# A change to a kernel

A Trainium2 kernel in raw Bass. Each change is traced through the code before it is run; then its result is given, and at the end why.

## The inputs

From the reference program:

~~~python
kernel_name = 'mk_xattn_seq_d4_seqx_r8_bc9e06'
~~~

The reference program's inputs, by name, type and shape:

~~~text
x: float32 [32, 64, 256]
ctx_2048: float32 [32, 64, 256]
mask_1x1xSxS2_fc1: float32 [1, 1, 64, 64]
mask_Bx1xSxS2_ff1: float32 [32, 1, 64, 64]
L0_xattn_w_qk: float32 [64, 64]
L0_xattn_w_v: float32 [64, 64]
L0_xattn_b_v: float32 [64]
L0_xattn_w_t: float32 [64, 64]
L0_xattn_b_t: float32 [64]
L1_xattn_ln1_s: float32 [256]
L1_xattn_ln1_b: float32 [256]
L1_xattn_w_qkv: float32 [256, 768]
L1_xattn_b_qkv: float32 [768]
L1_xattn_w_ao: float32 [256, 256]
L1_xattn_b_ao: float32 [256]
L1_xattn_ln2_s: float32 [256]
L1_xattn_ln2_b: float32 [256]
L1_xattn_w_q: float32 [256, 256]
L1_xattn_b_q: float32 [256]
L1_xattn_w_kv: float32 [256, 512]
L1_xattn_b_kv: float32 [512]
L1_xattn_w_co: float32 [256, 256]
L1_xattn_b_co: float32 [256]
L1_xattn_ln3_s: float32 [256]
L1_xattn_ln3_b: float32 [256]
L1_xattn_w1: float32 [256, 1024]
L1_xattn_b1: float32 [1024]
L1_xattn_w2: float32 [1024, 256]
L1_xattn_b2: float32 [256]
L2_xattn_ln1_s: float32 [256]
L2_xattn_ln1_b: float32 [256]
L2_xattn_w_qkv: float32 [256, 768]
L2_xattn_b_qkv: float32 [768]
L2_xattn_w_ao: float32 [256, 256]
L2_xattn_b_ao: float32 [256]
L2_xattn_ln2_s: float32 [256]
L2_xattn_ln2_b: float32 [256]
L2_xattn_w_q: float32 [256, 256]
L2_xattn_b_q: float32 [256]
L2_xattn_w_kv: float32 [256, 512]
L2_xattn_b_kv: float32 [512]
L2_xattn_w_co: float32 [256, 256]
L2_xattn_b_co: float32 [256]
L2_xattn_ln3_s: float32 [256]
L2_xattn_ln3_b: float32 [256]
L2_xattn_w1: float32 [256, 1024]
L2_xattn_b1: float32 [1024]
L2_xattn_w2: float32 [1024, 256]
L2_xattn_b2: float32 [256]
L3_xattn_ln1_w: float32 [256]
L3_xattn_ln1_b: float32 [256]
L3_xattn_ln2_w: float32 [256]
L3_xattn_ln2_b: float32 [256]
L3_xattn_maa_x: float32 [256]
L3_xattn_maa_w1: float32 [256, 160]
L3_xattn_maa_w2: float32 [5, 32, 256]
L3_xattn_maa_stack: float32 [5, 256]
L3_xattn_time_decay: float32 [256]
L3_xattn_decay_w1: float32 [256, 64]
L3_xattn_decay_w2: float32 [64, 256]
L3_xattn_faaaa: float32 [32, 8]
L3_xattn_Wr: float32 [256, 256]
L3_xattn_Wk: float32 [256, 256]
L3_xattn_Wv: float32 [256, 256]
L3_xattn_Wg: float32 [256, 256]
L3_xattn_Wo: float32 [256, 256]
L3_xattn_gn_w: float32 [256]
L3_xattn_gn_b: float32 [256]
L3_xattn_ffn_maa_k: float32 [256]
L3_xattn_ffn_maa_r: float32 [256]
L3_xattn_ffn_Wk: float32 [256, 256]
L3_xattn_ffn_Wr: float32 [256, 256]
L3_xattn_ffn_Wv: float32 [256, 256]
~~~

## The kernel

This version passes the check below. Parts that the changes do not touch are left out, as marked.

~~~python
from contextlib import ExitStack
import numpy as np
import concourse.bass as bass
from concourse import mybir
F32 = mybir.dt.float32
ALU = mybir.AluOpType
ACT = mybir.ActivationFunctionType
AX = mybir.AxisListType.X
P = 128
B, S, D = 32, 64, 256
T = B * S
NP = 4
GT = NP * P
GB = GT // S
# ... lines 15 to 29 left out
NMAA, RMAA, RDEC = 5, 32, 64
SETS = {"first": 3, "middle": 3, "last": 4}
# ... lines 32 to 40 left out
WL, WL_SETS, WL_COLS = packed(first=(("qk", 2 * D), ("v", D)), middle=(("ao", D), ("k2", D), ("v2", D), ("q2", D)),
                              last=(("co", D), ("w1", DFF)))
VL, VL_SETS, VL_COLS = packed(first=(("ln1_s", 2), ("ln1_b", 2), ("bq", 4), ("bk", 2)),
                              middle=(("ln2_s", 2), ("ln2_b", 2), ("bq2", 4), ("bk2", 2)),
                              last=(("ln3_s", 2), ("ln3_b", 2), ("b1", NJ)))
RL, RL_SETS, RL_COLS = packed(first=(("bv", D),), middle=(("bao", D), ("bv2", D), ("bco", D)), last=(("b2", D),))
# ... lines 47 to 56 left out
def build(nc, io):
    ctx = ExitStack()
    with ctx:
        def sb(name, *shape):
            return ctx.enter_context(nc.sbuf_tensor(name, [P, *shape], F32))
        ps = ctx.enter_context(nc.psum_tensor("ps", [P, 8, 512], F32))
        x_mid = nc.dram_tensor("x_mid", [T, D], F32, kind="Internal").ap()
        sem = lambda n: ctx.enter_context(nc.semaphore(n))
# ... lines 65 to 70 left out
        area = sb("area", max(sum(map(size, sizes_b.values())), sum(map(size, sizes_c.values()))))
        weights = {"ident": sb("ident", P)}
# ... lines 73 to 104 left out
def phase_a(nc, io, ps, w, x_mid, ld_b, ld_set):
    ctx = ExitStack()
    with ctx:
# ... lines 108 to 123 left out
        t_ps, gate_ok, keep_ok, out_ok = sem("t_ps"), sem("gate_ok"), sem("keep_ok"), sem("out_ok")
# ... lines 125 to 130 left out
        def _(sp):
# ... lines 132 to 140 left out
            with sp.Fori(0, NG - 1) as it:
# ... lines 142 to 145 left out
                sp.wait_ge(out_ok, NP * it + NP)
# ... lines 147 to 149 left out
            sp.wait_ge(out_ok, NP * NG)
# ... lines 151 to 153 left out
        def _(pool):
            pool.dma_start(w["ident"][:, :], io["ident"]).then_inc(ld_b, 16)
# ... lines 156 to 158 left out
            with pool.Fori(0, NG) as it:
                pool.wait_ge(out_free, it + 1)
                for p in range(NP):
                    pool.wait_ge(gate_ok, NP * it + p + 1)
                    pool.tensor_tensor(x_out[:, p, :], x_keep[:, p, :], gate[:, p % 2, :], ALU.add).then_inc(out_ok, 1)
# ... lines 164 to 222 left out
        def _(act):
            act.wait_ge(ld_w, 16 * 3)
            with act.Fori(0, NG) as it:
# ... lines 226 to 230 left out
                def exps(p):
# ... lines 232 to 234 left out
                    for i in range(4):
                        a = act.activation(att[:, p % 2, i, :], ps[:, EN + 2 * (p % 2) + i // 2, (i % 2) * D:(i % 2 + 1) * D],
                                           ACT.Exp, bias=neg_max[:, p, i:i + 1], accum_out=row_sum[:, p, i:i + 1])
                    a.then_inc(exp_ok, 1)
                def relu(p):
                    act.wait_ge(t_ps, NP * it + p + 1)
                    if p >= 2:
                        act.wait_ge(out_ok, NP * it + p - 1)
                    act.activation(gate[:, p % 2, :], ps[:, TPS, 0:D], ACT.Relu, bias=bt[:, 0:1]).then_inc(gate_ok, 1)
# ... lines 244 to 257 left out
        def _(dve):
            dve.wait_ge(ld_w, 16 * 3)
            with dve.Fori(0, NG) as it:
# ... lines 261 to 265 left out
                def values(p):
                    dve.wait_ge(xv_ps, NP * it + p + 1)
                    dve.tensor_tensor(xv_b[:, p % 2, :].rearrange("q (j c) -> q j c", j=2),
                                      ps[:, XV, 0:D].rearrange("q (j c) -> q j c", j=2),
                                      bv[:, :].unsqueeze(1).broadcast_to([P, 2, P]), ALU.add).then_inc(xvb_ok, 1)
# ... lines 271 to 293 left out
                values(0)
                for p in range(NP):
                    row_max(p)
                    scale_values(p)
                    if p + 1 < NP:
                        values(p + 1)
# ... lines 300 to 302 left out
def phase_b(nc, io, ps, w, x_mid, ld_b, ld_c, ld_set):
    ctx = ExitStack()
    with ctx:
# ... lines 306 to 315 left out
        bn, mv, var, rstd, xc = sb("bn", NP, 6), sb("mv", NP, 2), sb("var", NP), sb("rstd", NP), sb("xc", NP, D)
        minus_half, gate_mark = sb("minus_half", NP), sb("gate_mark", 1)
        hT = sb("hT", NC, GT)
        qM = [w["self_q"], sb("cross_q", NC, GB, 2, S)]
# ... lines 320 to 331 left out
        q_ps, q_ok, k_ps, k_low_ok, k_high_ok, v_ps, v_ok = (sems(2, n) for n in ("q_ps", "q_ok", "k_ps", "k_low_ok", "k_high_ok", "v_ps", "v_ok"))
        bn_ok, mv_ok, var_ok, rstd_ok, xc_ok = (sems(2, n) for n in ("bn_ok", "mv_ok", "var_ok", "rstd_ok", "xc_ok"))
        ln_ps, h_ok, bias_ok = sems(3, "ln_ps"), sems(3, "h_ok"), sems(3, "bias_ok")
# ... lines 335 to 338 left out
        m_ps, out_ok = sem("m_ps"), sem("out_ok")
# ... lines 340 to 342 left out
        def weight(n, c, a=0, b=None):
            lo, hi = WL[n]
            return w["wl"][:, c, lo + a:hi if b is None else lo + b]
        def vec(n, i, f=slice(0, P)):
            return w["vl"][f, VL[n][0] + i:VL[n][0] + i + 1]
# ... lines 348 to 351 left out
        def after(engine, semaphore, count):
            if not (isinstance(count, int) and count == 0):
                engine.wait_ge(semaphore, count)
        SC, PT, CX, YB = 0, 2, 4, 6
        CT, OUT = CX, CX + 1
        block = ctx.enter_context(nc.Block())
        @block.sync
        def _(sp):
# ... lines 360 to 364 left out
            def load_mask(n, src):
                sp.wait_ge(cmask_ok, 2 * n)
                for par in range(2):
                    sp.dma_start(raw_mask[par * S:(par + 1) * S, :, :], src).then_inc(ld_mask, 16)
# ... lines 369 to 371 left out
            def store(n, dst):
                sp.wait_ge(out_ok, NP * n + 2 * NP)
# ... lines 374 to 384 left out
            for par in range(2):
                sp.dma_start(raw_mask[par * S:(par + 1) * S, :, :], mask_rows[0]).then_inc(ld_mask, 16)
# ... lines 387 to 398 left out
            sp.wait_ge(q_ok[0], 4 * NG)
            sp.wait_ge(v_ok[0], 2 * NG)
            reload("first")
            load_x(n + 2, rows[0])
            store(n, rows[n])
            mark_ready("first", 1)
# ... lines 405 to 407 left out
            sp.wait_ge(q_ok[1], 4 * NG)
            sp.wait_ge(v_ok[1], 2 * NG)
# ... lines 410 to 430 left out
        def _(pool):
            pool.wait_ge(smask_ok, 2)
            pool.wait_ge(zero_ok, N_ZERO)
            def add_bias(ln, n, p):
                if ln < 2:
                    pool.wait_ge(xc_ok[ln], NP * n + p + 1 if ln == 0 else tile(0, n, p) + 1)
                    x = (x_in, x_cur)[ln]
                    pool.tensor_tensor(x[:, p, :], x[:, p, :], row(("bao", "bco")[ln]), ALU.add).then_inc(bias_ok[ln], 1)
                else:
                    pool.wait_ge(res_ok, tile(1, n, p) + 1)
                    pool.wait_ge(out_ok, NP * n + NP)
                    pool.tensor_tensor(x_mlp[:, p, :], x_cur[:, p, :], row("b2"), ALU.add).then_inc(bias_ok[ln], 1)
# ... lines 443 to 460 left out
            def cross(n, nxt):
# ... lines 462 to 464 left out
                if nxt is not None:
                    pool.wait_ge(ready["middle"], nxt + 1)
                for p in range(NP):
# ... lines 468 to 473 left out
                    if nxt is not None:
                        if p >= 2:
                            add_mask(0, nxt, p - 2)
                        add_bias(0, nxt, p)
                if nxt is None:
# ... lines 479 to 482 left out
            def self_attention(n, last):
                if last is None:
# ... lines 485 to 489 left out
                cubes = ((), (0, 1), (2, 3, 4), (5, 6)) if last is not None else ((),) * NP
                for p in range(NP):
                    if p >= 1:
                        inv_std(0, n, p - 1)
                    elif last is not None:
                        inv_std(1, last, NP - 1)
                    if p + 2 < NP:
                        add_mask(0, n, p + 2)
                    if p == 0 and last is not None:
                        add_bias(2, last, NP - 1)
                    for j in cubes[p][:1]:
                        cube(last, j)
                    if p >= 1:
                        add_bias(1, n, p - 1)
                    for j in cubes[p][1:]:
                        cube(last, j)
                if last is not None:
                    cube(last, NJ - 1)
                inv_std(0, n, NP - 1)
                add_bias(1, n, NP - 1)
            inv_std_first(0)
            self_attention(0, None)
            with pool.Fori(0, TURNS - 1) as it:
                inv_std_first(it + 1)
                cross(it, it + 1)
                self_attention(it + 1, it)
            cross(TURNS - 1, None)
        @block.tensor
# ... lines 518 to 526 stand in the diff
                for b in range(GB // 2):
                    t = (half * GB // 2 + b) * S
                    for odd in range(2):
                        for k in range(NC):
# ... lines 531 to 544 stand in the diff
                    pe.wait_ge(h_ok[0], 2 * n + 2)
                    pe.wait_ge(ready["first"], n + 1)
                project_T("qk", hT, c, q_ps[0])
            def keys_1(n, c):
                pe.wait_ge(q_ok[0], 4 * n + 2 * c + 2)
                project_T("qk", hT, c, k_ps[0], first=D)
            def values_1(n, half):
                pe.wait_ge((k_low_ok, k_high_ok)[half][0], n + 1)
                project_v("v", hT, half, v_ps[0])
            def keys_2(n, c, last):
                if c == 0:
                    pe.wait_ge(ld_enc, 16 * n + 16)
                    pe.wait_ge(ready["middle"], n + 1)
                if last is None:
                    pe.wait_ge(v_ok[0], 2 * n + c + 1)
# ... lines 560 to 578 stand in the diff
                    pe.wait_ge(k_low_ok[a], n + 1)
                    pe.wait_ge(k_high_ok[a], n + 1)
                after(pe, mul_ok, tile(a, n, p))
                for b in range(2):
                    for c in range(NC):
                        mm = pe.matmul(ps[:, SC + b, c * D:(c + 1) * D], qM[a][:, c, 2 * p + b, :, :].rearrange("f h q -> f (h q)"),
                                       kB[a][:, c, 2 * p + b, :, :].rearrange("f r k -> f (r k)"), start=True, stop=True)
                mm.then_inc(sc_ps, 1)
            def probs_T(a, n, p):
                pe.wait_ge(exp_ok, tile(a, n, p) + 1)
                for b in range(2):
                    for i in range(NPP):
                        mm = pe.transpose(ps[:, PT + b, i * P:(i + 1) * P],
                                          sc[:, p % 2, b, 2 * i:2 * i + 2, :].rearrange("q i k -> q (i k)"), w["ident"][:, :])
                    mm.then_inc(pT_ps, 1)
            def times_v(a, n, p):
                if p == 0:
                    pe.wait_ge(v_ok[a], 2 * n + 2)
                pe.wait_ge(pT_ok, 2 * tile(a, n, p) + 2)
                after(pe, c_ok, tile(a, n, p))
                after(pe, res_ok, tile(a, n, p))
                for b in range(2):
                    for i in range(NPP):
                        mm = pe.matmul(ps[:, CX + b, i * 2 * VW:(i + 1) * 2 * VW], pT[:, b, i, :], vP[a][:, 2 * p + b, i, :],
                                       start=True, stop=True)
                mm.then_inc(v_sum_ps, 1)
            def result_T(a, n, p):
                pe.wait_ge(tok_ok, tile(a, n, p) + 1)
                for b in range(2):
                    mm = pe.transpose(ps[:, CT, b * P:(b + 1) * P], c_tok[:, b, :], w["ident"][:, :])
                mm.then_inc(c_ps, 1)
            def out_project(a, n, p):
                if p == 0:
                    pe.wait_ge(ready[("middle", "last")[a]], n + 1)
                pe.wait_ge(c_ok, tile(a, n, p) + 1)
                for par in range(2):
                    mm = pe.matmul(ps[:, OUT, 0:D], cT[:, par, p * P:(p + 1) * P], weight(("ao", "co")[a], par),
                                   start=(par == 0), stop=(par == 1))
                mm.then_inc(o_ps, 1)
            def third_norm_T(n, nxt):
# ... lines 619 to 625 stand in the diff
                    pe.wait_ge(h_ok[2], 2 * n + 2)
                else:
                    pe.wait_ge(sq_ok, NJ * n + j - 1)
                for k in range(NC):
                    mm = pe.matmul(ps[:, YB + j % 2, :], weight("w1", k, j * P, (j + 1) * P), hT[:, k, :],
                                   start=(k == 0), stop=(k == NC - 1))
                mm.then_inc(hid_ps, 1)
            def mlp_out(n, p, nxt):
                if p == 0:
                    pe.wait_ge(g_ok, NJ * n + NJ)
# ... lines 636 to 642 stand in the diff
                mm.then_inc(m_ps, 1)
            def cross(n, nxt):
                beside = nxt is not None
                if beside:
                    first_norm_T(nxt)
                scores(1, n, 0)
                if beside:
                    queries_1(nxt, 0)
                scores(1, n, 1)
                if beside:
                    queries_1(nxt, 1)
                    keys_1(nxt, 0)
                for p in range(NP):
                    probs_T(1, n, p)
                    if p >= 1:
                        out_project(1, n, p - 1)
                    if p + 2 < NP:
                        scores(1, n, p + 2)
                    elif beside and p + 2 == NP:
                        scores(0, nxt, 0)
                    times_v(1, n, p)
                    if beside:
                        if p == 0:
                            keys_1(nxt, 1)
                        elif p + 1 < NP:
                            values_1(nxt, p - 1)
                        else:
                            scores(0, nxt, 1)
                    result_T(1, n, p)
                if not beside:
# ... lines 673 to 675 left out
                    hidden(n, 1)
                    for j in range(2, NJ):
                        hidden(n, j)
                    for p in range(NP):
                        mlp_out(n, p, None)
            def self_attention(n, last):
                beside = last is not None
                if not beside:
                    scores(0, n, 0)
                    scores(0, n, 1)
                for p in range(NP):
                    probs_T(0, n, p)
                    if p >= 1:
                        out_project(0, n, p - 1)
                    elif beside:
                        out_project(1, last, NP - 1)
                    if p + 2 < NP:
                        scores(0, n, p + 2)
                    times_v(0, n, p)
                    if beside:
                        if p == 0:
                            third_norm_T(last, n)
                        else:
                            for j in ((0, 1, 2), (3, 4, 5), (6, 7))[p - 1]:
                                hidden(last, j)
                    result_T(0, n, p)
# ... lines 702 to 713 stand in the diff
            for c in range(2):
                queries_1(0, c)
            for c in range(2):
                keys_1(0, c)
            for half in range(2):
                values_1(0, half)
            self_attention(0, None)
            with pe.Fori(0, TURNS - 1) as it:
                cross(it, it + 1)
                self_attention(it + 1, it)
            cross(TURNS - 1, None)
        @block.scalar
        def _(act):
            act.wait_ge(ld_b, 16 * N_B_CONST)
            act.wait_ge(zero_ok, N_ZERO)
            def norm_out(ln, n):
# ... lines 730 to 741 stand in the diff
                for r in range(NR):
                    f = slice(r * PF, (r + 1) * PF)
                    op = act.activation(kB[a][f, 0, :, r, :], ps[f, YB, :].rearrange("f (b k) -> f b k", k=S), ACT.Identity,
                                        bias=vec(("bk", "bk2")[a], 0, f))
                op.then_inc(k_low_ok[a], 1)
            def exps(a, n, p):
                act.wait_ge(sub_ok, tile(a, n, p) + 1)
                t = sc[:, p % 2, :, :, :].rearrange("q b i k -> q (b i k)")
                act.activation(t, t, ACT.Exp).then_inc(exp_ok, 1)
            def copy_pT(a, n, p):
                for b in range(2):
                    act.wait_ge(pT_ps, 2 * tile(a, n, p) + b + 1)
                    act.activation(pT[:, b, :, :].rearrange("k i q -> k (i q)"), ps[:, PT + b, :], ACT.Copy).then_inc(pT_ok, 1)
            def copy_cT(a, n, p):
                act.wait_ge(c_ps, tile(a, n, p) + 1)
                act.activation(cT[:, :, p * P:(p + 1) * P].rearrange("f h (b q) -> f b h q", b=2),
                               ps[:, CT, 0:D].rearrange("f (b h q) -> f b h q", b=2, h=2), ACT.Copy).then_inc(c_ok, 1)
            def pre_square(n, j):
                act.wait_ge(hid_ps, NJ * n + j + 1)
                if j >= 3:
                    act.wait_ge(g_ok, NJ * n + j - 2)
                act.activation(pre[:, j % 3, :], ps[:, YB + j % 2, :], ACT.Identity, bias=vec("b1", j)).then_inc(pre_ok, 1)
                act.activation(poly[:, j % 3, :], ps[:, YB + j % 2, :], ACT.Square, bias=vec("b1", j)).then_inc(sq_ok, 1)
            def tanh(n, j):
                act.wait_ge(arg_ok, NJ * n + j + 1)
                t = poly[:, j % 3, :]
                act.activation(t, t, ACT.Tanh, scale=GELU_C).then_inc(th_ok, 1)
            def cross(n, nxt):
# ... lines 770 to 779 stand in the diff
                        copy_cT(1, n, p - 1)
                    copy_pT(1, n, p)
                    if p + 1 < NP:
                        exps(1, n, p + 1)
                    elif beside:
                        exps(0, nxt, 0)
                if not beside:
                    copy_cT(1, n, NP - 1)
                    norm_out(2, n)
                    pre_square(n, 0)
                    for j in range(NJ):
                        if j + 1 < NJ:
                            pre_square(n, j + 1)
                        tanh(n, j)
            def self_attention(n, last):
                beside = last is not None
                if not beside:
                    exps(0, n, 0)
                for p in range(NP):
                    if p >= 1:
                        copy_cT(0, n, p - 1)
                    elif beside:
                        copy_cT(1, last, NP - 1)
                    copy_pT(0, n, p)
                    if p + 1 < NP:
                        exps(0, n, p + 1)
# ... lines 806 to 832 left out
                queries(1, n, 0)
                queries(1, n, 1)
            norm_out(0, 0)
            queries(0, 0, 0)
            queries(0, 0, 1)
# ... lines 838 to 844 left out
        def _(dve):
            for a in range(2):
                dve.memset(kB[a][:, :, :, :, :], 0.0).then_inc(zero_ok, 1)
                dve.memset(vP[a][:, :, :, :], 0.0).then_inc(zero_ok, 1)
            dve.wait_ge(zero_ok, 4)
            for a in range(2):
                for odd in range(2):
                    dve.memset(vP[a][odd * S:(odd + 1) * S, :, :, odd * VW + PF:odd * VW + VW], 1.0).then_inc(zero_ok, 1)
            dve.memset(minus_half[:, :], -0.5).then_inc(zero_ok, 1)
            dve.memset(inv_sum[:, :, :], 0.0).then_inc(out_ok, NP)
            dve.wait_ge(zero_ok, N_ZERO)
            dve.wait_ge(ld_b, 16 * N_B_CONST)
            dve.tensor_scalar(self_mul[:, :], w["self_mask"][:, :], HD ** -0.5, None, ALU.mult).then_inc(smask_ok, 1)
            dve.tensor_scalar(self_add[:, :], w["self_mask"][:, :], 10000.0, -10000.0, ALU.mult, ALU.add).then_inc(smask_ok, 1)
            dve.wait_ge(smask_ok, 2)
            def stats(s, count, src, tiles):
                for p in tiles:
                    dve.bn_stats(bn[:, p, :], src[:, p, :]).then_inc(bn_ok[s], 1)
                dve.wait_ge(bn_ok[s], count + tiles[-1] + 1)
                dve.memset(gate_mark[:, :], 0.0)
                for p in tiles:
                    dve.bn_aggr(mv[:, p, :], bn[:, p, :]).then_inc(mv_ok[s], 1)
                for p in tiles:
                    dve.wait_ge(mv_ok[s], count + p + 1)
                    dve.tensor_scalar(var[:, p:p + 1], mv[:, p, 1:2], EPS, None, ALU.add).then_inc(var_ok[s], 1)
            def norm(s, count, src, p):
                dve.wait_ge(rstd_ok[s], count + p + 1)
                dve.tensor_scalar(xc[:, p, :], src[:, p, :], mv[:, p, 0:1], rstd[:, p:p + 1], ALU.subtract, ALU.mult).then_inc(xc_ok[s], 1)
            def first_norm(n):
                dve.wait_ge(ld_x, 16 * n + 16)
                stats(0, NP * n, x_in, range(NP))
                for p in range(NP):
                    norm(0, NP * n, x_in, p)
            def keys_high(a, n):
                dve.wait_ge(k_ps[a], 2 * n + 2)
                for r in range(NR):
                    f = slice(r * PF, (r + 1) * PF)
                    op = dve.tensor_scalar(kB[a][f, 1, :, r, :], ps[f, YB + 1, :].rearrange("f (b k) -> f b k", k=S),
                                           vec(("bk", "bk2")[a], 1, f), None, ALU.add)
                op.then_inc(k_high_ok[a], 1)
            def values(a, n, half):
                dve.wait_ge(v_ps[a], 2 * n + half + 1)
                for odd in range(2):
                    h = slice(odd * S, (odd + 1) * S)
                    r = row(("bv", "bv2")[a])[h, odd * P:(odd + 1) * P]
                    op = dve.tensor_tensor(vP[a][h, 4 * half:4 * half + 4, :, odd * VW:odd * VW + PF],
                                           ps[h, YB + half, :].rearrange("k (b i e) -> k b i e", b=4, e=PF),
                                           r.rearrange("k (i e) -> k i e", e=PF).unsqueeze(1).broadcast_to([S, 4, NPP, PF]), ALU.add)
                op.then_inc(v_ok[a], 1)
            def cross_masks(n):
                dve.wait_ge(ld_mask, 32 * n + 32)
                dve.tensor_scalar(cross_mul[:, :, :], raw_mask[:, :, :], HD ** -0.5, None, ALU.mult).then_inc(cmask_ok, 1)
                dve.tensor_scalar(cross_add[:, :, :], raw_mask[:, :, :], 10000.0, -10000.0, ALU.mult, ALU.add).then_inc(cmask_ok, 1)
                dve.wait_ge(cmask_ok, 2 * n + 2)
            def mask(a, n, p):
                dve.wait_ge(sc_ps, tile(a, n, p) + 1)
                if a == 0:
                    dve.tensor_tensor(sc[:, p % 2, :, :, :].rearrange("q b i k -> q (b i) k"),
                                      ps[:, SC:SC + 2, :].rearrange("q b (i k) -> q (b i) k", k=S),
# ... lines 904 to 908 left out
            def subtract_max(a, n, p):
                dve.wait_ge(add_ok, tile(a, n, p) + 1)
                t = sc[:, p % 2, :, :, :].rearrange("q b i k -> q (b i) k")
                dve.tensor_reduce(neg_max[:, p % 2, :], t, AX, ALU.max, negate=True).then_inc(max_ok, 1)
                dve.wait_ge(max_ok, tile(a, n, p) + 1)
                dve.tensor_tensor(t, t, neg_max[:, p % 2, :].unsqueeze(2).broadcast_to([P, 2 * NPAIR, S]), ALU.add).then_inc(sub_ok, 1)
            def normalize(a, n, p):
                dve.wait_ge(v_sum_ps, tile(a, n, p) + 1)
                pairs = ps[:, CX:CX + 2, 0:NPAIR * VW].rearrange("q b (i v) -> q b i v", v=VW)
                dve.reciprocal(inv_sum[:, :, :], pairs[:, :, :, PF:VW].rearrange("q b i v -> q b (i v)")).then_inc(inv_ok, 1)
                dve.wait_ge(inv_ok, tile(a, n, p) + 1)
                for par in range(2):
                    h = slice(par * S, (par + 1) * S)
                    op = dve.tensor_tensor(c_tok[h, :, :].rearrange("q b (i d) -> q b i d", d=HD),
                                           pairs[h, :, :, par * HD:(par + 1) * HD],
                                           inv_sum[h, :, :].unsqueeze(3).broadcast_to([S, 2, NPAIR, HD]), ALU.mult)
                op.then_inc(tok_ok, 1)
            def residual(a, n, p):
                dve.wait_ge(o_ps, tile(a, n, p) + 1)
                dve.wait_ge(bias_ok[a], NP * n + p + 1)
                if a == 0 and not isinstance(n, int):
# ... lines 930 to 933 left out
            def behind(a, n, p):
                norm(1, tile(a, n, 0), x_cur, p)
            def cubic(n, j):
                dve.wait_ge(sq_ok, NJ * n + j + 1)
                t = poly[:, j % 3, :]
                dve.tensor_scalar(t, t, 0.044715, 1.0, ALU.mult, ALU.add).then_inc(poly_ok, 1)
            def gelu(n, j):
                dve.wait_ge(th_ok, NJ * n + j + 1)
                dve.scalar_tensor_tensor(act_g[:, j, :], poly[:, j % 3, :], 1.0, pre[:, j % 3, :], ALU.add, ALU.mult).then_inc(g_ok, 1)
            def result(n, p):
                if p == 0:
                    dve.wait_ge(out_free, n + 1)
                dve.wait_ge(m_ps, NP * n + p + 1)
                dve.wait_ge(bias_ok[2], NP * n + p + 1)
                dve.scalar_tensor_tensor(x_out[:, p, :], ps[:, YB + p % 2, 0:D], 0.5, x_mlp[:, p, :], ALU.mult, ALU.add).then_inc(out_ok, 1)
            def cross(n, nxt):
                beside = nxt is not None
                if beside:
                    first_norm(nxt)
                mask(1, n, 0)
                mask(1, n, 1)
                subtract_max(1, n, 0)
                subtract_max(1, n, 1)
                if beside:
                    dve.wait_ge(ready["first"], nxt + 1)
                for p in range(NP):
                    if p >= 1:
                        residual(1, n, p - 1)
                    if p + 2 < NP:
# ... lines 963 to 982 stand in the diff
                    cubic(n, 0)
                    for j in range(NJ):
                        if j + 1 < NJ:
                            cubic(n, j + 1)
                        gelu(n, j)
                    for p in range(NP):
                        result(n, p)
            def self_attention(n, last):
                beside = last is not None
                if not beside:
                    mask(0, n, 0)
                    mask(0, n, 1)
                    subtract_max(0, n, 0)
                    subtract_max(0, n, 1)
                for p in range(NP):
                    if p >= 1:
# ... lines 999 to 1004 stand in the diff
                        cubic(last, 2)
                    if beside and p == 3:
                        gelu(last, 3)
                        cubic(last, 5)
                    if p >= 1:
                        behind(0, n, p - 1)
                    elif beside:
                        behind(1, last, NP - 1)
# ... lines 1013 to 1024 stand in the diff
                            gelu(last, 1)
                            cubic(last, 3)
                            gelu(last, 2)
                            cubic(last, 4)
                        elif p == 3:
                            gelu(last, 4)
                            cubic(last, 6)
                            gelu(last, 5)
                if beside:
                    cubic(last, 7)
                    gelu(last, 6)
                residual(0, n, NP - 1)
                dve.wait_ge(ready["middle"], n + 1)
                keys_high(1, n)
# ... lines 1039 to 1049 stand in the diff
            values(0, 0, 0)
            values(0, 0, 1)
            self_attention(0, None)
            with dve.Fori(0, TURNS - 1) as it:
                cross(it, it + 1)
                self_attention(it + 1, it)
            cross(TURNS - 1, None)
def phase_c(nc, io, ps, w, x_mid, ld_c):
    ctx = ExitStack()
    with ctx:
        def sb(name, *shape):
            return ctx.enter_context(nc.sbuf_tensor("c_" + name, [P, *shape], F32))
        def sem(name):
            return ctx.enter_context(nc.semaphore("c_" + name))
        NS = NC * RS
        ORDER = (1, 0, 2, 3, 4)
        OUTS = 11
        PROJ_DONE = (1, 5, 7, 9, 11)
        x_in, x_cur, x_out = sb("x_in", NP, D), sb("x_cur", NP, D), sb("x_out", NP, D)
        s0, prev = sb("s0", NS, GB), sb("prev", 2, NC, GB)
        bn, mv, var, rstd, xc = sb("bn", NP, 6), sb("mv", NP, 2), sb("var", NP), sb("rstd", NP), sb("xc", NP, D)
        gate_mark = sb("gate_mark", 1)
        minus_half, eps = sb("minus_half", NP), sb("eps", 1)
        xn = [sb(f"xn{n}", NC, GB, S + 1) for n in (1, 2)]
        sx, xx = sb("sx", NC, GT), sb("xx", NC, GT)
        maa = sb("maa", 2, GT)
# ... lines 1076 to 1088 left out
        bn_ok, mv_ok, var_ok, rstd_ok, xc_ok, ln_ps, xn_ok = (sem(n) for n in ("bn_ok", "mv_ok", "var_ok", "rstd_ok", "xc_ok", "ln_ps", "xn_ok"))
        state_ok, sx_ok, xx_ok, maa_ps, maa_ok = (sem(n) for n in ("state_ok", "sx_ok", "xx_ok", "maa_ps", "maa_ok"))
        mix_ps, mix_ok, x5_ok, proj_ps = (sem(n) for n in ("mix_ps", "mix_ok", "x5_ok", "proj_ps"))
        dec_ok, dexp_ok, decay_ok, k_ok, v_ok, r_ok, th_ok, gg_ok = (sem(n) for n in ("dec_ok", "dexp_ok", "decay_ok", "k_ok", "v_ok", "r_ok", "th_ok", "gg_ok"))
        ruk_ok, ruk_ps, vb_ps, kv_ok, st_ok, rs_ok, red_ps, bonus_ok, att_ok = (sem(n) for n in ("ruk_ok", "ruk_ps", "vb_ps", "kv_ok", "st_ok", "rs_ok", "red_ps", "bonus_ok", "att_ok"))
        mean_ps, dm_ok, sqr_ok, var_ps, gvar_ok, grstd_ok, nrm_ok, gn_ok, o_ok = (sem(n) for n in ("mean_ps", "dm_ok", "sqr_ok", "var_ps", "gvar_ok", "grstd_ok", "nrm_ok", "gn_ok", "o_ok"))
        o_ps, res_ok, ff_in_ok, kk_ps, relu_ok, kk_ok, rr_ps, rr_ok, ff_ps, ff_ok, out_ok = (sem(n) for n in ("o_ps", "res_ok", "ff_in_ok", "kk_ps", "relu_ok", "kk_ok", "rr_ps", "rr_ok", "ff_ps", "ff_ok", "out_ok"))
        rows = x_mid.rearrange("(g p q) d -> g q p d", p=NP, q=P)
        out_rows = io["out"].rearrange("(g p q) d -> g q p d", p=NP, q=P)
        def weight(n, c, a=0, b=None):
            lo, hi = WC[n]
            return w["wc"][:, c, lo + a:hi if b is None else lo + b]
        def vec(n, c):
            return w["vc"][:, VC[n] + c:VC[n] + c + 1]
# ... lines 1103 to 1108 left out
        def _(sp):
            def store(it):
                sp.wait_ge(out_ok, NP * it + NP)
# ... lines 1112 to 1129 left out
        def _(pool):
            pool.wait_ge(const_ok, 3)
            with pool.Fori(0, NG) as it:
                def inv_std(ln, tiles):
                    pool.wait_ge(var_ok, 2 * NP * it + ln * NP + tiles.stop)
# ... lines 1135 to 1149 left out
        def _(pe):
            pe.wait_ge(ld_c, 16 * N_C_CONST)
            with pe.Fori(0, NG) as it:
                def norm_T(ln):
                    for p in range(NP):
                        pe.wait_ge(xc_ok, 2 * NP * it + ln * NP + p + 1)
                        for c in range(NC):
                            mm = pe.transpose(ps[:, LN + c, p * P:(p + 1) * P], xc[:, p, c * P:(c + 1) * P], w["ident"][:, :])
                    mm.then_inc(ln_ps, 1)
                def mix(n):
                    i = ORDER[n]
                    src, first = (w["maa2a"], RMAA * i) if i < 4 else (w["maa2b"], 0)
                    f = slice(first, first + RMAA)
# ... lines 1163 to 1167 left out
                def bank_free(m):
# ... lines 1169 to 1175 left out
                    else:
                        pe.wait_ge((k_ok, v_ok, r_ok)[(old - 3) // 2], NC * it + (old - 3) % 2 + 1)
                def project(n, name, m0):
                    pe.wait_ge(x5_ok, NMAA * NC * it + n * NC + NC)
                    for c in range(NC):
                        bank_free(m0 + c)
                        for k in range(NC):
                            mm = pe.matmul(ps[:, PROJ + (m0 + c) % 4, :], weight(name, k, c * P, (c + 1) * P), x5[:, n % 2, k, :],
                                           start=(k == 0), stop=(k == NC - 1))
                        mm.then_inc(proj_ps, 1)
                norm_T(0)
                pe.wait_ge(xx_ok, NC * it + NC)
                for i, (rows_, bank) in enumerate(((P, MAA), (RMAA, MAA + 1))):
                    for k in range(NC):
                        mm = pe.matmul(ps[0:rows_, bank, :], weight("maa1", k, i * P, i * P + rows_), xx[:, k, :],
# ... lines 1191 to 1196 left out
                for k in range(NC):
                    mm = pe.matmul(ps[0:RDEC, PROJ, :], weight("dec1", k), x5[:, 0, k, :], start=(k == 0), stop=(k == NC - 1))
# ... lines 1199 to 1218 left out
                pe.wait_ge(v_ok, NC * it + NC)
# ... lines 1220 to 1237 left out
                for p in range(NP):
                    if p >= 2:
                        pe.wait_ge(res_ok, NP * it + p - 1)
                    for k in range(NC):
                        mm = pe.matmul(ps[:, OUT + p % 2, 0:D], oT[:, k, p * P:(p + 1) * P], weight("o", k), start=(k == 0), stop=(k == NC - 1))
                    mm.then_inc(o_ps, 1)
                norm_T(1)
                pe.wait_ge(ff_in_ok, 2 * NC * it + 2 * NC)
                for c in range(NC):
                    for k in range(NC):
                        mm = pe.matmul(ps[:, KK + c, :], weight("fk", k, c * P, (c + 1) * P), x5[:, 0, k, :], start=(k == 0), stop=(k == NC - 1))
                    mm.then_inc(kk_ps, 1)
                for p in range(NP):
                    if p >= 2:
                        pe.wait_ge(rr_ok, NP * it + p - 1)
                    for k in range(NC):
                        mm = pe.matmul(ps[:, RR + p % 2, 0:D], x5[:, 1, k, p * P:(p + 1) * P], weight("fr", k), start=(k == 0), stop=(k == NC - 1))
                    mm.then_inc(rr_ps, 1)
                pe.wait_ge(kk_ok, NC * it + NC)
                for p in range(NP):
                    if p >= 2:
                        pe.wait_ge(ff_ok, NP * it + p - 1)
                    for k in range(NC):
                        mm = pe.matmul(ps[:, FF + p % 2, 0:D], kk[:, k, p * P:(p + 1) * P], weight("fv", k), start=(k == 0), stop=(k == NC - 1))
                    mm.then_inc(ff_ps, 1)
        @block.scalar
        def _(act):
            act.wait_ge(ld_c, 16 * N_C_CONST)
            act.wait_ge(const_ok, 3)
            with act.Fori(0, NG) as it:
                def norm_out(ln, scale, bias):
                    act.wait_ge(ln_ps, 2 * it + ln + 1)
                    for c in range(NC):
                        act.activation(xn[ln][:, c, :, 1:S + 1], seqs(ps[:, LN + c, :]), ACT.Identity, bias=vec(bias, c), scale=vec(scale, c)).then_inc(xn_ok, 1)
# ... lines 1272 to 1281 left out
                for c in range(NC):
                    act.wait_ge(proj_ps, OUTS * it + 2 + c)
                    act.activation(dexp[:, c, :], ps[:, PROJ + 1 + c, :], ACT.Exp, bias=vec("decay", c)).then_inc(dexp_ok, 1)
# ... lines 1285 to 1287 left out
                for dst, ok, m in ((kF, k_ok, 3), (vF, v_ok, 5), (rF, r_ok, 7)):
# ... lines 1289 to 1297 left out
                for c in range(NC):
                    act.wait_ge(var_ps, NC * it + c + 1)
                    act.activation(gn_var[:, c, :], ps[:, VAR + c, :], ACT.Ln, bias=eps[:, 0:1]).then_inc(gvar_ok, 1)
# ... lines 1301 to 1303 left out
                for c in range(NC):
                    act.wait_ge(nrm_ok, NC * it + c + 1)
                    act.activation(nrm[:, c, :], nrm[:, c, :], ACT.Identity, bias=vec("gn_b", c), scale=vec("gn_w", c)).then_inc(gn_ok, 1)
# ... lines 1307 to 1317 left out
        def _(dve):
# ... lines 1319 to 1323 left out
            with dve.Fori(0, NG) as it:
                def stats(ln, src, tiles):
                    n = 2 * NP * it + ln * NP
# ... lines 1327 to 1335 left out
                def norm(ln, src, tiles):
                    for p in tiles:
                        dve.wait_ge(rstd_ok, 2 * NP * it + ln * NP + p + 1)
                        dve.tensor_scalar(xc[:, p, :], src[:, p, :], mv[:, p, 0:1], rstd[:, p:p + 1], ALU.subtract, ALU.mult).then_inc(xc_ok, 1)
                def shift(ln):
                    dve.wait_ge(xn_ok, 2 * NC * it + (ln + 1) * NC)
                    if ln == 0:
                        dve.wait_ge(state_ok, 3 * it + 2)
                    for c in range(NC):
                        dve.tensor_tensor(seqs(sx[:, c, :]), xn[ln][:, c, :, 0:S], xn[ln][:, c, :, 1:S + 1], ALU.subtract).then_inc(sx_ok, 1)
# ... lines 1346 to 1349 left out
                for c in range(NC):
                    dve.wait_ge(sx_ok, 2 * NC * it + c + 1)
                    dve.scalar_tensor_tensor(seqs(xx[:, c, :]), seqs(sx[:, c, :]), vec("maa_x", c), xn[0][:, c, :, 1:S + 1], ALU.mult, ALU.add).then_inc(xx_ok, 1)
                for n in range(NMAA):
                    if n >= 2:
                        dve.wait_ge(proj_ps, OUTS * it + PROJ_DONE[n - 2])
                    for c in range(NC):
                        m = n * NC + c
                        dve.wait_ge(mix_ps, NMAA * NC * it + m + 1)
                        dve.scalar_tensor_tensor(x5[:, n % 2, c, :], ps[:, MIX + m % 4, :], vec(f"st{ORDER[n]}", c), sx[:, c, :], ALU.add, ALU.mult).then_inc(mix_ok, 1)
                for c in range(NC):
                    dve.wait_ge(r_ok, NC * it + c + 1)
                    dve.wait_ge(k_ok, NC * it + c + 1)
                    dve.scalar_tensor_tensor(ruk[:, c, :], rF[:, c, :], vec("u", c), kF[:, c, :], ALU.mult, ALU.mult).then_inc(ruk_ok, 1)
# ... lines 1364 to 1409 left out
                for i, mixer in enumerate(("fmk", "fmr")):
                    for c in range(NC):
                        dve.wait_ge(sx_ok, 2 * NC * it + NC + c + 1)
                        dve.scalar_tensor_tensor(seqs(x5[:, i, c, :]), seqs(sx[:, c, :]), vec(mixer, c), xn[1][:, c, :, 1:S + 1], ALU.mult, ALU.add).then_inc(ff_in_ok, 1)
                dve.wait_ge(out_free, it + 1)
                for p in range(NP):
# ... lines 1416 to 1419 left out
                    dve.scalar_tensor_tensor(x_out[:, p, :], ff[:, p % 2, :], 0.5, x_cur[:, p, :], ALU.mult, ALU.add).then_inc(out_ok, 1)
def kernel(**inputs):
# ... lines 1422 to 1448 left out
    def head_chunks(v):
        out = np.zeros((P, 2 * NC), f4)
        for c in range(NC):
            for par, rows in enumerate((even_head, ~even_head)):
                out[rows, 2 * c + par] = chunks(v)[rows, c]
# ... lines 1454 to 1477 left out
    lay["ident"] = (i == j)
# ... lines 1479 to 1493 left out
~~~

## The check

Each version is built for the chip and then run in the instruction-level simulator with its race detector on. The run must end, and the outputs must be finite and agree with the reference within bounds. A version can fail by a data race, a semaphore race, a deadlock, NaN or inf, wrong values, a read of memory that it has not written, or a refusal by the build. The simulator fills memory that was never written with NaN and refuses most reads of bytes that still belong to an earlier tile. The race detector takes semaphore waits and drains, with what follows from them, as order. Queue order serves between TensorE's matmuls and transposes, except in the row-tile case below; on another engine it does not order a compute instruction's write after an earlier compute instruction's read, whatever the distance. It also counts as data races, when nothing orders them, two engines on one PSUM bank and 32-partition quadrant, reads included; two matmuls from different row tiles of one tiling mode into one bank and quadrant; and two Pool instructions in which different Q7 cores both read or both write the same 16 partitions, the cores being counted from each operand's start partition. A wait on an engine's compute instruction covers its earlier compute instructions. Most reads of SBUF or PSUM bytes last written under another tensor's name are refused, padding included.

## Change 1, to the kernel above

~~~diff
--- before.py
+++ after.py
@@ -518,9 +518,9 @@
         def _(pe):
             pe.wait_ge(ld_b, 16 * N_B_CONST)
             pe.wait_ge(zero_ok, N_ZERO)
-            def project_T(name, rhs, c, done, first=0):
+            def project_T(name, rhs, c, done, first=0, bank=YB):
                 for k in range(NC):
-                    mm = pe.matmul(ps[:, YB + c, :], weight(name, k, first + c * P, first + (c + 1) * P), rhs[:, k, :],
+                    mm = pe.matmul(ps[:, bank + c, :], weight(name, k, first + c * P, first + (c + 1) * P), rhs[:, k, :],
                                    start=(k == 0), stop=(k == NC - 1))
                 mm.then_inc(done, 1)
             def project_v(name, lhs, half, done):
@@ -531,14 +531,17 @@
                             mm = pe.matmul(ps[odd * S:(odd + 1) * S, YB + half, b * P:(b + 1) * P], lhs[:, k, t:t + S],
                                            weight(name, k, odd * P, (odd + 1) * P), start=(k == 0), stop=(k == NC - 1))
                 mm.then_inc(done, 1)
+            NORM_BANK = (YB, CX, YB)
             def norm_T(ln, n):
                 for p in range(NP):
                     pe.wait_ge(xc_ok[min(ln, 1)], (NP * n if ln == 0 else tile(ln - 1, n, 0)) + p + 1)
                     for c in range(NC):
-                        mm = pe.transpose(ps[:, YB + c, p * P:(p + 1) * P], xc[:, p, c * P:(c + 1) * P], w["ident"][:, :])
+                        mm = pe.transpose(ps[:, NORM_BANK[ln] + c, p * P:(p + 1) * P], xc[:, p, c * P:(c + 1) * P], w["ident"][:, :])
                 mm.then_inc(ln_ps[ln], 1)
             def first_norm_T(n):
-                after(pe, q_ok[1], 4 * n)
+                if not isinstance(n, int):
+                    pe.wait_ge(out_ok, NP * n)
+                after(pe, v_ok[1], 2 * n)
                 norm_T(0, n)
             def queries_1(n, c):
                 if c == 0:
@@ -560,19 +563,12 @@
                 else:
                     pe.wait_ge(sq_ok, NJ * last + NJ - 1 + c)
                 project_T("k2", enc, c, k_ps[1])
-            def second_norm_T(n, last):
-                if last is None:
-                    pe.wait_ge(k_low_ok[1], n + 1)
-                    pe.wait_ge(k_high_ok[1], n + 1)
-                else:
-                    pe.wait_ge(out_ok, NP * last + 2 * NP)
-                norm_T(1, n)
             def values_2(n, half):
-                pe.wait_ge(h_ok[1], 2 * n + 2)
+                pe.wait_ge((k_low_ok, k_high_ok)[half][1], n + 1)
                 project_v("v2", enc, half, v_ps[1])
             def queries_2(n, c):
-                pe.wait_ge(v_ok[1], 2 * n + c + 1)
-                project_T("q2", hT, c, q_ps[1])
+                pe.wait_ge(h_ok[1], 2 * n + 2)
+                project_T("q2", hT, c, q_ps[1], bank=PT)
             def scores(a, n, p):
                 if p == 0:
                     pe.wait_ge(q_ok[a], 4 * n + 4)
@@ -619,7 +615,7 @@
                 if nxt is not None:
                     pe.wait_ge(v_ok[0], 2 * nxt + 2)
                 else:
-                    pe.wait_ge(q_ok[1], 4 * n + 4)
+                    pe.wait_ge(out_ok, NP * n + NP)
                 norm_T(2, n)
             def hidden(n, j):
                 if j < 2:
@@ -636,7 +632,7 @@
                 if p >= 2:
                     pe.wait_ge(out_ok, NP * n + NP + p - 1)
                 elif nxt is not None:
-                    pe.wait_ge((k_low_ok, k_high_ok)[p][1], nxt + 1)
+                    pe.wait_ge(v_ok[1], 2 * nxt + p + 1)
                 for j in range(NJ):
                     mm = pe.matmul(ps[:, YB + p % 2, 0:D], act_g[:, j, p * P:(p + 1) * P], w["w2"][:, j, :],
                                    start=(j == 0), stop=(j == NJ - 1))
@@ -702,12 +698,15 @@
                 keys_2(n, 0, last)
                 out_project(0, n, NP - 1)
                 keys_2(n, 1, last)
-                if beside:
-                    for p in range(NP):
-                        mlp_out(last, p, n)
-                second_norm_T(n, last)
                 values_2(n, 0)
                 values_2(n, 1)
+                if beside:
+                    mlp_out(last, 0, n)
+                    mlp_out(last, 1, n)
+                norm_T(1, n)
+                if beside:
+                    mlp_out(last, 2, n)
+                    mlp_out(last, 3, n)
                 queries_2(n, 0)
                 queries_2(n, 1)
             first_norm_T(0)
@@ -730,12 +729,12 @@
                 act.wait_ge(ready[("first", "middle", "last")[ln]], n + 1)
                 act.wait_ge(ln_ps[ln], n + 1)
                 for c in range(NC):
-                    act.activation(hT[:, c, :], ps[:, YB + c, :], ACT.Identity, bias=vec(f"ln{ln + 1}_b", c),
+                    act.activation(hT[:, c, :], ps[:, (YB, CX, YB)[ln] + c, :], ACT.Identity, bias=vec(f"ln{ln + 1}_b", c),
                                    scale=vec(f"ln{ln + 1}_s", c)).then_inc(h_ok[ln], 1)
             def queries(a, n, c):
                 act.wait_ge(q_ps[a], 2 * n + c + 1)
                 for par in range(2):
-                    act.activation(qM[a][:, c, :, par, :], ps[:, YB + c, :].rearrange("f (b q) -> f b q", q=S), ACT.Identity,
+                    act.activation(qM[a][:, c, :, par, :], ps[:, (YB, PT)[a] + c, :].rearrange("f (b q) -> f b q", q=S), ACT.Identity,
                                    bias=vec(("bq", "bq2")[a], 2 * c + par), scale=w["parity"][:, par:par + 1]).then_inc(q_ok[a], 1)
             def keys_low(a, n):
                 act.wait_ge(k_ps[a], 2 * n + 1)
@@ -770,10 +769,10 @@
                 beside = nxt is not None
                 if beside:
                     norm_out(0, nxt)
+                    queries(0, nxt, 0)
+                    queries(0, nxt, 1)
                 exps(1, n, 0)
                 if beside:
-                    queries(0, nxt, 0)
-                    queries(0, nxt, 1)
                     keys_low(0, nxt)
                 for p in range(NP):
                     if p >= 1:
@@ -963,20 +962,21 @@
                         mask(1, n, p + 2)
                     elif beside and p + 2 == NP:
                         mask(0, nxt, 0)
+                    if p >= 1:
+                        behind(1, n, p - 1)
+                    normalize(1, n, p)
                     if beside:
                         if p == 0:
                             keys_high(0, nxt)
                         elif p + 1 < NP:
                             values(0, nxt, p - 1)
-                    if p >= 1:
-                        behind(1, n, p - 1)
-                    normalize(1, n, p)
                     if p + 2 < NP:
                         subtract_max(1, n, p + 2)
                     elif beside:
-                        if p + 1 == NP:
+                        if p + 2 == NP:
+                            subtract_max(0, nxt, 0)
+                        else:
                             mask(0, nxt, 1)
-                        subtract_max(0, nxt, p + 2 - NP)
                 if not beside:
                     residual(1, n, NP - 1)
                     behind(1, n, NP - 1)
@@ -999,6 +999,7 @@
                         residual(0, n, p - 1)
                     elif beside:
                         residual(1, last, NP - 1)
+                        subtract_max(0, n, 1)
                     if p + 2 < NP:
                         mask(0, n, p + 2)
                     if beside and p == 2:
@@ -1013,12 +1014,11 @@
                     normalize(0, n, p)
                     if p == 0:
                         cross_masks(n)
-                    if beside and p == 1:
-                        cubic(last, 0)
                     if p + 2 < NP:
                         subtract_max(0, n, p + 2)
                     if beside:
                         if p == 1:
+                            cubic(last, 0)
                             cubic(last, 1)
                             gelu(last, 0)
                         elif p == 2:
@@ -1039,11 +1039,11 @@
                 if beside:
                     gelu(last, 7)
                 behind(0, n, NP - 1)
+                values(1, n, 0)
+                values(1, n, 1)
                 if beside:
                     for p in range(NP):
                         result(last, p)
-                values(1, n, 0)
-                values(1, n, 1)
             dve.wait_ge(ready["first"], 1)
             first_norm(0)
             keys_high(0, 0)
~~~

### Trace

1. Hunks in order.
- `project_T` gains `bank=YB`.
- `NORM_BANK = (YB, CX, YB)`: `norm_T(1)` moves to banks 4 and 5. `first_norm_T` waits `out_ok` and `v_ok[1]` instead of `q_ok[1]`.
- `second_norm_T` goes. `values_2` waits `k_low_ok`/`k_high_ok`; `queries_2` waits `h_ok[1]` and writes PT, banks 2 and 3.
- `third_norm_T(n, None)` waits `out_ok`. `mlp_out` p<2 waits `v_ok[1]`.
- PE tail of `self_attention`: values_2, mlp_out 0 and 1, norm_T(1), mlp_out 2 and 3, queries_2.
- ACT: `norm_out` and `queries` read the new banks; `queries(0)` moves ahead of `exps(1, n, 0)`.
- DVE `cross`: keys_high/values move after normalize; `subtract_max(0, nxt, 1)` moves into `self_attention`.
- DVE `self_attention`: `cubic(last, 0)` moves; `values(1)` moves ahead of the `result` loop.

2. Banks 4 and 5 under `norm_T(1, n)`. Could the p=0 transpose overwrite OUT (bank 5) while `residual(0, n, 3)` reads it? `xc_ok` for p=0 does not cover that read. But PE has passed `values_2(n, 1)`, which waits `k_high_ok[1] >= n+1`. DVE issues `keys_high(1, n)` after `residual(0, n, NP - 1)`, and the wait covers earlier DVE instructions. For bank 4, `out_project(0, n, 3)` waited `c_ok`, after `copy_cT` read CT. The next writer, `times_v(1, n, 0)`, follows `queries_2`, whose `h_ok[1] >= 2n+2` covers both `norm_out` reads. Closed.

3. Banks 2 and 3 under `queries_2`. The last reader is `copy_pT(0, n, 3)`; `times_v(0, n, 3)` waited `pT_ok` for both halves. The next writer is `probs_T(1, n, 0)`; before it, `scores(1, n, 0)` waits `q_ok[1] >= 4n+4`, after the ACT reads. The operands are ordinary PSUM outputs, 512 fp32 wide, one bank each. Closed.

4. Banks 6 and 7 through the tail. `keys_2` c=0,1 fill 6 and 7. `values_2(n, 0)` waits `k_low_ok`, the reader of 6; `values_2(n, 1)` waits `k_high_ok`, the reader of 7. `mlp_out(last, 0)` and `(last, 1)` wait `v_ok[1] >= 2n+1` and `2n+2`, the reads by `values(1, n, half)`. `mlp_out` 2 and 3 wait for results 0 and 1.
The counter `out_ok` starts at NP=4 from the memset. With nxt=1, `out_ok >= 4` holds at once. With nxt=3, 12 = 4 + 2 turns of 4, so the results of turns 0 and 1 are in, which is all that ran. `v_ok[1] >= 2*nxt` covers `values(1)`. For the last `cross`, `out_ok >= NP*n + NP` covers the results of n-1, and `times_v(1, n, 0)` waited `v_ok[1] >= 2n+2`. Closed.

5. Deadlock in the tail? DVE: gelu 7, behind(0, n, 3), values 0 and 1, results 0..3. PE: values_2 0 and 1 need only keys; mlp_out 0 and 1 need gelu 7 and the values; norm_T needs behind; mlp_out 2 and 3 need results 0 and 1. Each side gets what it needs in turn. No cycle.

6. Deadlock in `cross`? ACT's `queries(0, nxt, 1)` needs PE's `queries_1(nxt, 1)`, which sits behind `scores(1, n, 1)`. That needs `mul_ok` from `mask(1, n, 0)`, not `exps`. DVE's `normalize(1, n, 0)` needs `times_v`, which PE issues before `keys_1(nxt, 1)`. `subtract_max(0, n, 1)` now follows `residual(1, last, 3)`. The latter needs `out_project(1, last, 3)`, preceded on PE by `probs_T(0, n, 0)`, which needs only exp tile 0, issued at the end of ACT's `cross`. Tile 1 is still subtracted before tile 2. No cycle.

7. `hT`. `norm_out(1, n)` overwrites it after `hidden(last, 7)`; `ln_ps[1]` is a later PE event, so it covers those reads. `norm_out(0, nxt)` waits `ln_ps[0]`, after `queries_2`. Closed.

8. `xc`, the SBUF source of the moved transposes. Its next writer is `first_norm(nxt)` on DVE: `dve.tensor_scalar(xc[:, p, :], ...)`. Before the change, `values(1, n, ...)` closed DVE's tail with `v_ps[1]`, posted after `second_norm_T` on PE, so every transpose read was ordered ahead of that write. Now `values_2` precedes `norm_T(1, n)`, and `v_ps[1] >= 2n+2` says nothing about those reads.
Middle turn: `result(last, 2)` waits `m_ps` from `mlp_out(last, 2)`, issued after `norm_T(1, n)`. The Trainium skill's TensorE page has MATMULs completing in program order, so the reads are covered.
First turn: `self_attention(0, None)` has `beside` false. PE runs values_2(0, 0), values_2(0, 1), norm_T(1, 0), queries_2. DVE runs behind(0, 0, 3), values(1, 0, 0), values(1, 0, 1), and no `result`. It then enters the loop at it=0 with `cross(0, 1)` and `first_norm(1)`.

9. Does anything else order that write after PE's reads? `first_norm(1)` waits `ld_x >= 32`, `bn_ok[0]`, `mv_ok[0]` and `rstd_ok[0]`. The `bn_ok`/`mv_ok` chain is DVE's own. `rstd_ok[0]` comes from Pool's `inv_std_first(1)`; Pool's previous work, `add_bias(1, 0, 3)`, waits `xc_ok[1]`, a DVE event from before the transposes. `ready["first"]`, waited later in `cross`, comes after the write. `ld_x` is posted by an SP load into `x_in`, whose readers are the residuals of turn 0; the waits of `load_x` and of `inv_std_first` are left out. The printed turn-0 waits (`v_ps[1] >= 2` and the statistics chain) never reach `ln_ps[1]`, `h_ok[1]` or `q_ok[1]`. So `xc[:, p, :]` is written by DVE while PE may still read it.

10. Elsewhere in `xc`: `behind(1, n, 0)` in `cross` follows `residual(1, n, 0)`, which waits `o_ps`, later on PE than `first_norm_T`. `enc` is read by `values_2`; its reload waits are left out, but `values_2` now ends earlier, so an old bound can only loosen. These places add no fault.

11. Weighing: the PSUM moves and the orderings close. The open place is turn 0, where the `result` waits that shield `xc` in later turns do not exist and the reordered `values_2` no longer does the job. Only a left-out SP or Pool wait could order it. The forecast is a data race between PE's `norm_T(1, 0)` reads of `xc` and DVE's `first_norm(1)` writes.

Verdict before the run: it fails with a data race (chance of passing: 30 in 100).

### Result

The version failed with a data race.

~~~text
RaceCondition: Single-core race (core 0)
WRITE(b_xc) without proper synchronization with prior op READ(b_xc) which is PE instruction #453, but this WRITE is only synchronized with PE instructions through #452.
Prior Instruction I-1104 :  PE Matmult wait:S[b_xc_ok2]>=1 out=[dt.float32@ps_set+2048:[[4096, 128], [1, 128]]] in=[dt.float32@ident_set:[[128, 128], [1, 128]], dt.float32@b_xc_set:[[1024, 128], [1, 128]]] start_tensor_calc=True stop_tensor_calc=True is_transpose=True tile_size=(128, 128) tile_position=(0, 0) 
Current Instruction I-2492 : DVE TensorScalarPtr wait:S[b_rstd_ok1]>=R[DVE_tmp_2477] out=[dt.float32@b_xc_set:[[1024, 128], [1, 256]]] in=[dt.float32@b_x_in_set:[[1024, 128], [1, 256]], dt.float32@b_mv_set:[[8, 128], [1, 1]], dt.float32@b_rstd_set:[[4, 128], [1, 1]]] op0=AluOpType.subtract reverse0=False op1=AluOpType.mult reverse1=False apply_transpose=False is_tensor_scalar_addr=False is_scalar_tensor_tensor=False is_tensor_tensor_scan=False negate_second_output=False  update:S[b_xc_ok1]++1
~~~

## Trying a fix

Steps 8 and 9 found this fault. The write is `first_norm(1)`'s; PE #453, writing `ps_set+2048` (bank 4), is the first transpose of `norm_T(1, 0)`; #452 ends `values_2(0, 1)`. DVE must wait for `ln_ps[1]` before overwriting `xc`, keeping the new order.

~~~diff
--- before.py
+++ after.py
@@ -873,4 +873,5 @@
                 dve.wait_ge(ld_x, 16 * n + 16)
                 stats(0, NP * n, x_in, range(NP))
+                after(dve, ln_ps[1], n)
                 for p in range(NP):
                     norm(0, NP * n, x_in, p)
~~~

`norm_T(1, n - 1)` posts the n-th increment of `ln_ps[1]` on its last transpose, so the wait covers all eight reads; n = 0 emits no wait. PE's later increments follow the counted ones, so no semaphore race arises. The transposes need only DVE work issued before `first_norm`, so no cycle closes. Other `xc` writers follow `o_ps` waits. The remaining risk is a second fault hidden behind this one, perhaps in a left-out reload wait. Chance of passing: 84 in 100.

The patched version passed the check.

The run confirms the cure under the detector; it was not run on a chip. The added order is what turn 0 lacked; in later turns `result` already supplied it. DVE's statistics still run before the wait, and the reordering stays. One claim is too strong: "The transposes need only DVE work". PE reaches them after `values_2`, which also waits `k_low_ok` from ACT, and `xc_ok` needs Pool's `rstd`. No cycle follows.

## Why change 1 failed

The deciding rule comes from the check and the code: a write on one engine needs a wait that covers another engine's earlier reads of the same bytes. Before the change, PE ran `second_norm_T` ahead of `values_2`, so DVE's `v_ps[1]` wait protected `xc` even in turn 0.

Results on a chip could be wrong too: the Trainium skill's overview calls unsynchronized access by parallel engines to the same memory a real hazard.

The trace in hindsight. The forecast was right, and for the right cause. Step 8 decided it, by setting the first turn, which has no `result` loop, apart from the middle turns.

Step 9 left a doubt over the left-out waits of `load_x` and `inv_std_first`; the message settles it, since no wait brought DVE past the `values_2` matmuls. Two details of step 9 are inexact, without effect on the forecast. The `xc_ok[1]` event that `add_bias(1, 0, 3)` waits for is sure to come before the transposes of tile 3 only; what counts is that it waits for none of them. And `x_in` is read by `first_norm` and by Pool's `add_bias(0, ...)` too, not by the residuals alone. Step 10 cleared the reload of `enc` without seeing its left-out waits; the patched version passed with `values_2` still in its new place, which settles that for the check only. No second fault showed.

To carry over. When a change reorders work on one engine so that a semaphore no longer comes after some reads, look for what else orders the next write of that buffer, and test the first turn separately, where the overlapped work that supplies a wait may be absent.
